# Cross-attention followed by a routed gated feed-forward layer

A Trainium2 kernel in raw Bass, and a series of changes to it. Each change is traced through the code, then its result is given.

Every engine runs the same program of turns, one batch item per turn, and each turn has 32 steps, one for each pair of 16 heads and 2 query tiles. From turn `LAG` (5) on, a turn also carries feed-forward work for a group of four earlier batch items, and `group_end` transposes `acc`, adds the residual held in `yt` and stores the result. `MISC` places 30 smaller tensor-engine jobs (transposes, projections, router logits) at fixed steps, alternating between the two `ps_m` banks. The sync engine moves data, the scalar engine does exponentials and copies, and the vector and pool engines do reductions, normalisation and the high/low splits that keep matmul precision. Ordering between engines comes from semaphores; a `Count` turns "the nth event of item b + d" into a semaphore value.

## The inputs

The reference program's inputs, by name, type and shape:

~~~text
x: float32 [16, 256, 256]
fside_BxSxS_0: float32 [16, 256, 256]
ctx_1024: float32 [16, 256, 256]
L0_xattn_Wq: float32 [256, 256]
L0_xattn_bq: float32 [256]
L0_xattn_Wk: float32 [256, 256]
L0_xattn_bk: float32 [256]
L0_xattn_Wv: float32 [256, 256]
L0_xattn_bv: float32 [256]
L0_xattn_Wp: float32 [256, 256]
L0_xattn_bp: float32 [256]
L0_ffn_w_router: float32 [256, 8]
L0_ffn_w_gating: float32 [256, 8]
L0_ffn_w_gate: float32 [8, 256, 1024]
L0_ffn_w_up: float32 [8, 256, 1024]
L0_ffn_w_down: float32 [8, 1024, 256]
~~~

## The kernel

This version passes the check below. Parts that the changes do not touch are left out, as marked.

~~~python
from contextlib import ExitStack
import concourse.bass as bass
from concourse import mybir
ALU = mybir.AluOpType
ACT = mybir.ActivationFunctionType
AX = mybir.AxisListType
F32 = mybir.dt.float32
F32R = mybir.dt.float32r
F16 = mybir.dt.float16
BF16 = mybir.dt.bfloat16
P = 128
SLOTS = 4
LN_EPS = 1e-5
CW_EPS = 1e-9
GATE_SCALE = 10.0
def kernel_body(nc, x, ctx1, ctx2, Wq, bq, Wk, bk, Wv, bv, Wp, bp, w_router, w_gating,
                              w_gate, w_up, w_down, out):
    B, N, D = x.shape
    E, _, F = w_gate.shape
    HD = 16
    H = D // HD
    QT = N // P
    KC = 4
    NK = KC * P
    DC = D // P
    STEPS = H * QT
    AHEAD = 12
    BEHIND = 5
    RING = 8
    PAIRS = H // 2
    HS = SLOTS * HD
    VW = 3 * HD + 1
    OCT = 8
    NOCT = STEPS // OCT
    DVE_LOW = (1, 3, 5, 7)
    SCALE = float(HD) ** -0.5
    T = B * N
    assert (N, D, H, B) == (256, 256, 16, 16) and F == 1024 and E == 8
    GB = 4
    GROUPS = B // GB
    LAG = GB + 1
    FC = 2
    UF = FC * P
    UPT = STEPS // GB
    UPE = F // UF
    EPT = UPT // UPE
    TURNS = GB * GROUPS
    assert EPT * GB == E
    d_x1 = nc.dram_tensor("d_x1", [T, D], F32, kind="Internal").ap()
    d_xh = nc.dram_tensor("d_xh", [P, DC, T], F32, kind="Internal").ap()
    d_xl = nc.dram_tensor("d_xl", [P, DC, T], F32, kind="Internal").ap()
    d_cw = nc.dram_tensor("d_cw", [E, T], F32, kind="Internal").ap()
    def rows(a):
        return a.rearrange("b (t p) d -> b p t d", p=P)
# ... lines 55 to 57 left out
    with ExitStack() as ctx:
        def sem(name):
            return ctx.enter_context(nc.semaphore(name))
        def sb(name, shape, dt=F32):
            return ctx.enter_context(nc.sbuf_tensor(name, shape, dt))
        def pb(name, shape, dt=F32):
            return ctx.enter_context(nc.psum_tensor(name, shape, dt))
        with ExitStack() as early:
            def raw(name, shape, dt=F32):
                return early.enter_context(nc.sbuf_tensor(name, shape, dt))
# ... lines 68 to 73 left out
        zeros = sb("zeros", [P, 4, 16])
        ident_r = sb("ident_r", [P, P], F32R)
        neg_half = sb("neg_half", [P, QT])
        wq_hi, wq_lo = sb("wq_hi", [P, DC, D], F32R), sb("wq_lo", [P, DC, D], F32R)
        wkv_hi, wkv_lo = sb("wkv_hi", [P, DC, 2 * D], F32R), sb("wkv_lo", [P, DC, 2 * D], F32R)
        wp_hi, wp_lo = sb("wp_hi", [P, DC, D], F32R), sb("wp_lo", [P, DC, D], F32R)
        wr = sb("wr", [P, DC, 2, 2 * E], F32R)
        brow = sb("brow", [2, 4, D], F32R)
        minus_one = sb("minus_one", [2, P], F32R)
        X = sb("X", [P, QT, D])
        st = sb("st", [P, QT, 6])
        mv = sb("mv", [P, QT, 6])
        ve = sb("ve", [P, QT])
        rstd = sb("rstd", [P, QT])
        XN = sb("XN", [P, QT, D])
# ... lines 89 to 91 left out
        QK = sb("QK", [P, QT, D])
        VF = sb("VF", [P, KC, D])
# ... lines 94 to 99 left out
        VS = sb("VS", [P, KC, H, VW], BF16)
# ... lines 101 to 104 left out
        ATT = sb("ATT", [P, QT, D])
        zT_hi, zT_lo = sb("zT_hi", [P, DC, N], F32R), sb("zT_lo", [P, DC, N], F32R)
        X1 = sb("X1", [P, QT, D])
        st2 = sb("st2", [P, QT, 6])
        mv2 = sb("mv2", [P, QT, 6])
        ve2 = sb("ve2", [P, QT])
        rstd2 = sb("rstd2", [P, QT])
        lgs = sb("lgs", [P, QT, 2 * E])
        lmax = sb("lmax", [P, QT, 2])
        ldif = sb("ldif", [P, QT, 2, E])
        lexp = sb("lexp", [P, QT, 2, E])
        lsum = sb("lsum", [P, QT, 2])
        cprod = sb("cprod", [P, QT, E])
        csum = sb("csum", [P, QT])
# ... lines 119 to 130 left out
        W = [dict(g=(sb(f"wg_hi{n}", [P, DC, UF], F32R), sb(f"wg_lo{n}", [P, DC, UF], F32R)),
# ... lines 132 to 142 left out
            def __init__(self, name, per):
                self.sem, self.per = sem(name), per
# ... lines 145 to 148 left out
        CHUNKS = FC * STEPS
# ... lines 150 to 176 left out
        avs_done = Count("avs_done", 4); rsum_done = Count("rsum_done", 4); att_done = Count("att_done", 4)
        aT_ps = Count("aT_ps", 1); aT_h = Count("aT_h", 1); aT_l = Count("aT_l", 1)
        o_ps = Count("o_ps", 1); x1_done = Count("x1_done", 1)
        st2_done = Count("st2_done", 2); mv2_done = Count("mv2_done", 5); ve2_done = Count("ve2_done", 1)
        rstd2_done = Count("rstd2_done", 1); x2_done = Count("x2_done", 2)
        x2T_ps = Count("x2T_ps", 1); x2T_h = Count("x2T_h", 1); x2T_l = Count("x2T_l", 1)
        lg_ps = Count("lg_ps", 1); lgs_done = Count("lgs_done", 1); lmax_done = Count("lmax_done", 1); ldif_done = Count("ldif_done", 1)
        lexp_done = Count("lexp_done", 2); lsum_done = Count("lsum_done", 1)
        cprod_done = Count("cprod_done", 1); csum_done = Count("csum_done", 2)
        cden_done = Count("cden_done", 1); crec_done = Count("crec_done", 1); cw_done = Count("cw_done", 1)
        cwT_ps = Count("cwT_ps", 1); cwT_done = Count("cwT_done", 1)
        LOOP_FROM = 2
        CONSTS = 12
        W_PARTS = 12
        class Turn:
            def __init__(self, b, low=None, attn=True):
                self.b, self.fixed = b, isinstance(b, int)
                self.low = b if self.fixed else low
                self.ffn, self.attn, self.last = self.low >= LAG, attn, self.fixed and b == LAG + TURNS - 1
            def has(self, d):
                return self.attn and (not self.fixed or 0 <= self.b + d < B)
            def wait(self, eng, count, d, nth):
                off = d * count.per + nth
                if self.fixed:
                    if self.b * count.per + off > 0:
                        eng.wait_ge(count.sem, self.b * count.per + off)
                else:
                    assert self.low * count.per + off > 0
                    eng.wait_ge(count.sem, self.b * count.per + off)
            def wait_ffn(self, eng, count, nth):
                self.wait(eng, count, -LAG, nth)
            def at(self, d):
                return bass.ds(self.b + d, 1)
        def turns(eng, body, first_weights=None, before_ffn=None, group_end=None):
            for b in range(-2, LOOP_FROM):
                body(Turn(b))
            if first_weights:
                first_weights()
            with eng.Fori(LOOP_FROM, LAG) as b:
                body(Turn(b, LOOP_FROM))
            if before_ffn:
                before_ffn()
            with eng.Fori(LAG, LAG + 2 * GB, GB) as first:
                with eng.Fori(first, first + GB) as b:
                    body(Turn(b.with_bounds(min_val=LAG, max_val=LAG + 2 * GB - 1), LAG))
                if group_end:
                    group_end(first, False)
            for b in range(LAG + 2 * GB, LAG + 3 * GB):
                body(Turn(b))
            if group_end:
                group_end(LAG + 2 * GB, False)
            with eng.Fori(LAG + 3 * GB, LAG + 4 * GB - 1) as b:
                body(Turn(b, LAG + 3 * GB, attn=False))
            body(Turn(LAG + 4 * GB - 1, attn=False))
            if group_end:
                group_end(LAG + 3 * GB, True)
        MISC = [(0, "qm", 1, 0, qm_done, 2), (1, "xT", 0, 1, xT_l, 1), (2, "kT", 7, 0, kT_done, 8),
                (3, "cT", 0, 1, cT_l, 1), (4, "qm", 2, 0, qm_done, 3), (5, "qT", 3, 0, qT_done, 4),
                (6, "q", 0, 1, q_done, 1), (8, "qm", 3, 0, qm_done, 4), (9, "aT", 0, -1, aT_l, 1),
                (10, "kv", 0, 1, v_done, 1), (11, "kv", 1, 1, v_done, 2), (12, "qm", 4, 0, qm_done, 5),
                (13, "o", 0, -1, x1_done, 1), (15, "qT", 0, 1, qT_done, 1), (16, "qm", 5, 0, qm_done, 6),
                (17, "kT", 0, 1, kT_done, 1), (18, "kT", 1, 1, kT_done, 2), (19, "kT", 2, 1, kT_done, 3),
                (20, "qm", 6, 0, qm_done, 7), (21, "kT", 3, 1, kT_done, 4), (22, "x2T", 0, -1, x2T_l, 1),
                (23, "qT", 1, 1, qT_done, 2), (24, "qm", 7, 0, qm_done, 8), (25, "lg", 0, -1, ldif_done, 1),
                (26, "kT", 4, 1, kT_done, 5), (27, "qT", 2, 1, qT_done, 3), (28, "qm", 0, 1, qm_done, 1),
                (29, "kT", 5, 1, kT_done, 6), (30, "kT", 6, 1, kT_done, 7), (31, "cwT", 0, -1, cwT_done, 1)]
        def misc(turn, step):
            for n, (s, name, k, d, _, _) in enumerate(MISC):
                if s == step and turn.has(d):
                    return n, name, k, d
            return None, None, None, None
# ... lines 248 to 250 left out
        def one_bank(turn, banks, i):
            return banks[0] if turn.ffn else banks[i % 2]
        def octet_bank(turn, o):
            return ps_a[:] if turn.ffn or o % 2 else ps_o[:].rearrange("p c n -> p (c n)")
        def wait_read_out(eng, turn, count, d, i):
            turn.wait(eng, count, d, i if turn.ffn else i - 1)
        def bank(n):
            return ps_m[n % 2]
        def wait_bank(eng, turn, n):
# ... lines 260 to 267 left out
            while m >= 0:
# ... lines 269 to 272 left out
                m -= 2
        def item_at(step, ahead):
            i = step + ahead
            return (i // STEPS, i % STEPS)
        V_AT = ((3, 5, 0), (0, 14, 1), (1, 22, 1), (2, 30, 1))
        def v_source(o):
            return VF[:, :, o * 4 * HD:(o + 1) * 4 * HD].rearrange("p c (h d) -> p c h d", d=HD)
        def v_rest():
            return vres[:].rearrange("p c (h d) -> p c h d", d=HD)
        def v_part(o, s):
            return VS[:, :, 4 * o:4 * o + 4, s * HD:(s + 1) * HD]
        def by_dve(i):
            return i % OCT in DVE_LOW
        def low_parts(i, dve):
            return sum(by_dve(j) == dve for j in range(i))
        def slots(stack, t, a, b, step):
            return stack[:, t * H:(t + QT) * H, a:b:step, :]
# ... lines 290 to 292 left out
        def heads(flat):
            return flat.rearrange("p t (h d) -> p (t h) d", d=HD)
# ... lines 295 to 299 left out
        def _(eng):
            for n, w in enumerate((Wq, Wk, Wv, Wp)):
                eng.dma_start(wraw[:, n], w.rearrange("(c p) n -> p c n", p=P)).then_inc(w_in, 16)
            eng.dma_start(rraw[:, :, 0:E], w_router.rearrange("(c p) n -> p c n", p=P)).then_inc(w_in, 16)
            eng.dma_start(rraw[:, :, E:2 * E], w_gating.rearrange("(c p) n -> p c n", p=P)).then_inc(w_in, 16)
            for n, v in enumerate((bq, bk, bv, bp)):
                eng.dma_start(braw[:, n], v.rearrange("(o n) -> o n", o=1).broadcast_to([2, D])).then_inc(w_in, 16)
            def one(v, turn, d):
                return v[turn.at(d)].rearrange("o p t d -> p (o t) d")
            def body(turn):
                for step in range(STEPS):
                    if step == 0 and turn.has(-1):
                        turn.wait(eng, x1_out, -2, 16)
                        turn.wait(eng, x2_done, -2, QT)
                        eng.dma_start(X1[:], one(x_v, turn, -1)).then_inc(xr_in.sem, 16)
                    if step == 3 and turn.has(2):
                        turn.wait(eng, xn_done, 1, QT)
                        eng.dma_start(X[:], one(x_v, turn, 2)).then_inc(x_in.sem, 16)
                    if step == 5 and turn.has(2):
                        turn.wait(eng, cT_ps, 1, 1)
                        eng.dma_start(C1[:], one(c1_v, turn, 2)).then_inc(c1_in.sem, 16)
                    if step == 8 and turn.has(1):
                        turn.wait(eng, v_3, 0, NOCT)
                        eng.dma_start(VF[:, QT:KC, :], one(c2_v, turn, 1)).then_inc(c2_in.sem, 16)
                    if step == 16 and turn.has(-1):
                        turn.wait(eng, x1_done, -1, 1)
                        eng.dma_start(x1_v[:, bass.ds((turn.b - 1) * QT, QT), :], X1[:]).then_inc(x1_out.sem, 16)
                    if step == 24 and turn.has(-1):
                        cols = bass.ds((turn.b - 1) * N, N)
                        turn.wait(eng, x2T_h, -1, 1)
                        eng.dma_start(d_xh[:, :, cols], zT_hi[:].bitcast(F32)).then_inc(x2_out.sem, 16)
                        turn.wait(eng, x2T_l, -1, 1)
                        eng.dma_start(d_xl[:, :, cols], zT_lo[:].bitcast(F32)).then_inc(x2_out.sem, 16)
                    if step == 31 and turn.has(-1):
                        turn.wait(eng, cwT_done, -1, 1)
                        eng.dma_start(d_cw[:, bass.ds((turn.b - 1) * N, N)], cwT[:]).then_inc(cw_out.sem, 16)
                    if turn.ffn:
                        ffn_loads(turn, step)
# ... lines 338 to 376 left out
            def first_weights():
                for n in range(3):
                    eng.wait_ge(wl_done.sem, n + 1)
                    load_weights(n, 0, 1)
            def before_ffn():
                for k in range(GB):
                    eng.wait_ge(x2_out.sem, 32 * (k + 1))
                    load_tokens(k, 0)
                for k in range(GB):
                    eng.wait_ge(cw_out.sem, 16 * (k + 1))
                    load_combine(k, 0, 0)
            def group_end(first, last):
                b0 = first - LAG
                normed = first + GB + 2
                eng.wait_ge(xn_done.sem, min(normed, B) * QT if isinstance(first, int) else normed * QT)
                for k in range(GB):
                    eng.wait_ge(x1_out.sem, b0 * 16 + 16 * (k + 1))
                    eng.dma_start(yt[k][:], x1_v[:, bass.ds((b0 + k) * QT, QT), :]).then_inc(x1t_in[k], 16)
                for k in range(GB):
                    eng.wait_ge(y_done, b0 + (k + 1))
                    eng.dma_start(out_v[:, bass.ds((b0 + k) * QT, QT), :], yt[k][:]).then_inc(y_out[k], 16)
                for k in range(GB):
                    eng.wait_ge(y_out[k], b0 * (16 // GB) + 16)
                    eng.nop(nofuse=True)
# ... lines 401 to 406 left out
        def _(pe):
# ... lines 408 to 410 left out
            def project(ps, col, width, a, t, w, bias=None):
                if bias is not None:
                    pe.matmul(ps[:, col:col + width], minus_one[:], brow[:, bias].rearrange("p b n -> p (b n)"),
                              start=True, stop=False)
                n = 0 if bias is None else 1
                last = n + 3 * DC - 1
                for act, wt in passes(a, w):
                    for c in range(DC):
                        mm = pe.matmul(ps[:, col:col + width], act[:, c, t * P:(t + 1) * P], wt[:, c, :],
                                       start=(n == 0), stop=(n == last))
                        n += 1
                return mm
# ... lines 423 to 430 left out
            def do_misc(turn, n, name, k, d):
                ps = bank(n)
                wait_bank(pe, turn, n)
                if name == "xT":
                    turn.wait(pe, xn_done, 1, QT)
                    transpose_in(ps, XN).then_inc(xT_ps.sem, 1)
                elif name == "cT":
# ... lines 438 to 448 left out
                elif name == "kT":
# ... lines 450 to 452 left out
                    for t in range(KC):
                        mm = pe.transpose(ps[:, t * P:(t + 1) * P].bitcast(F32R), stack_block(kstack, t, k),
                                          ident_r[:])
                    mm.then_inc(kT_ps.sem, 1)
                elif name == "qm":
                    pe.matmul(ps[:, 0:N], ident_r[:], QTs[:, k, :], start=True, stop=False)
                    turn.wait(pe, mq_l, d, k + 1)
                    for t in range(QT):
                        mm = pe.matmul(ps[:, t * P:(t + 1) * P], mq[k % 2][:, t, :], ident_r[:],
                                       start=False, stop=(t == QT - 1))
                    mm.then_inc(qm_ps.sem, 1)
                elif name == "qT":
                    if k == 0:
                        turn.wait(pe, qs_h, 1, 1)
                        turn.wait(pe, qs_l, 1, 1)
                    for pr in range(2):
                        for t in range(QT):
                            mm = pe.transpose(ps[:, pr * N + t * P:pr * N + (t + 1) * P].bitcast(F32R),
                                              stack_block(qstack, t, 2 * k + pr), ident_r[:])
                    mm.then_inc(qT_ps.sem, 1)
                elif name == "aT":
                    turn.wait(pe, att_done, -1, NOCT)
                    transpose_in(ps, ATT).then_inc(aT_ps.sem, 1)
                elif name == "o":
# ... lines 477 to 479 left out
                elif name == "x2T":
                    turn.wait(pe, x2_done, -1, QT)
                    transpose_in(ps, XN).then_inc(x2T_ps.sem, 1)
                elif name == "lg":
                    turn.wait(pe, x2T_h, -1, 1)
                    turn.wait(pe, x2T_l, -1, 1)
                    for t in range(QT):
                        col = t * 4 * E
                        for c in range(DC):
                            pe.matmul(ps[:, col:col + 4 * E], zT_hi[:, c, t * P:(t + 1) * P],
                                      wr[:, c].rearrange("p s e -> p (s e)"), start=(c == 0), stop=False)
                        for c in range(DC):
                            mm = pe.matmul(ps[:, col:col + 2 * E], zT_lo[:, c, t * P:(t + 1) * P], wr[:, c, 0, :],
                                           start=False, stop=(c == DC - 1))
                    mm.then_inc(lg_ps.sem, 1)
                elif name == "cwT":
                    turn.wait(pe, cw_done, -1, 1)
                    for t in range(QT):
                        mm = pe.transpose(ps[0:E, t * P:(t + 1) * P], cw[:, t, :], ident[:])
                    mm.then_inc(cwT_ps.sem, 1)
            def finish_misc(n, name):
                a, w, bias, count = {"q": ((xT_hi, xT_lo), (wq_hi, wq_lo), slice(0, 1), q_ps),
                                     "o": ((zT_hi, zT_lo), (wp_hi, wp_lo), slice(3, 4), o_ps)}[name]
                project(bank(n), D, D, a, 1, w, bias).then_inc(count.sem, 1)
            def gate_up(k, w, q):
                ff = slice(q * P, (q + 1) * P)
                for col, name in ((0, "g"), (N, "u")):
                    n = 0
                    for tok, wt in passes((xh, xl), w[name]):
                        for c in range(DC):
                            mm = pe.matmul(ps_gu[q][:, col:col + N], wt[:, c, ff], tok[:, c, k, :],
                                           start=(n == 0), stop=(n == 3 * DC - 1))
                            n += 1
                mm.then_inc(gu_ps.sem, 1)
            def gate_up_ahead(turn, step, q):
                if turn.last and step == STEPS - 1:
# ... lines 516 to 524 left out
            def down(turn, step, q):
# ... lines 526 to 531 left out
                for c in range(DC):
                    for n, (hid, wt) in enumerate(passes((h_hi[q], h_lo[q]), W[unit % 2]["d"])):
                        mm = pe.matmul(ps_o[:, c, :], wt[:, q, c * P:(c + 1) * P], hid[:],
                                       start=(q == 0 and c == 0 and n == 0),
                                       stop=(q == FC - 1 and c == DC - 1 and n == 2))
                mm.then_inc(d_ps.sem, 1)
            def before_ffn():
                pe.wait_ge(max_done.sem, LAG * STEPS + AHEAD)
                pe.wait_ge(exp_done.sem, LAG * STEPS)
                for count in (avs_done, rsum_done):
                    pe.wait_ge(count.sem, LAG * NOCT - 1)
                pe.wait_ge(wl_done.sem, 2)
                pe.wait_ge(xhl_in[0].sem, 32)
                for q in range(FC):
                    gate_up(0, W[0], q)
            def group_end(first, last):
                pe.wait_ge(acc_done.sem, (first - LAG) * STEPS + (GB * STEPS + 1))
                for k in range(GB):
                    if k:
                        pe.wait_ge(y_done, first - (LAG - k))
                    for t in range(QT):
                        for c in range(DC):
                            mm = pe.transpose(ps_o[:, t, c * P:(c + 1) * P], acc[:, c, k, t * P:(t + 1) * P], ident[:])
                    mm.then_inc(y_ps, 1)
                pe.wait_ge(y_done, first - (LAG - GB))
            pe.wait_ge(const_ready, CONSTS)
            pe.wait_ge(w_split, W_PARTS)
# ... lines 559 to 617 left out
        def _(act):
# ... lines 619 to 634 left out
            def weights_ahead(turn, step):
                unit, n = step // GB, step % GB
                if turn.ffn and n < 3 and not (turn.last and unit == UPT - 1):
                    turn.wait_ffn(act, fw_in[n], 16 * (unit + 2))
                    turn.wait_ffn(act, d_ps if n == 2 else gu_ps, unit * (FC * GB) + 1)
                    weights_high(W[(unit + 1) % 2], n)
            def first_weights():
                for n in range(3):
                    act.wait_ge(fw_in[n].sem, 16)
                    weights_high(W[0], n)
            def before_ffn():
                for q in range(FC):
                    act.wait_ge(gu_ps.sem, q + 1)
                    tanh_of(q)
                    act.wait_ge(hf_done.sem, q + 1)
                    high_of(q)
            def body(turn):
                for step in range(STEPS):
# ... lines 653 to 673 left out
                    if name == "qm":
                        turn.wait(act, qm_ps, d, k + 1)
                        turn.wait(act, t_ps, d, 4 * k - 4)
                        act.activation(QMs[k % 2][:], ps[:, 0:N], ACT.Copy).then_inc(qm_done.sem, 1)
                    if name == "kv":
                        turn.wait(act, kv_ps, 1, k + 1)
# ... lines 680 to 684 left out
                    if name == "qT":
                        turn.wait(act, qT_ps, d, k + 1)
                        turn.wait(act, qm_ps, d - 1, 2 * k + 2)
                        act.activation(QTs[:, 2 * k:2 * k + 2, :].rearrange("p r n -> p (r n)"), ps[:],
                                       ACT.Copy).then_inc(qT_done.sem, 1)
                    if name == "cwT":
                        turn.wait(act, cwT_ps, -1, 1)
# ... lines 692 to 708 left out
                    for o, at, d in V_AT:
                        if step == at and turn.has(d):
                            if o == 0:
                                turn.wait(act, v_done, d, QT)
                                turn.wait(act, c2_in, d, 16)
                            turn.wait(act, av_ps, d - 1, OCT * (o + 1))
                            act.activation(v_part(o, 0), v_source(o), ACT.Copy).then_inc(v_1.sem, 1)
                        if step == at + 1 and turn.has(d):
                            turn.wait(act, v_r, d, o + 1)
                            act.activation(v_part(o, 1), v_rest(), ACT.Copy).then_inc(v_2.sem, 1)
                    if step == 26 and turn.has(-1):
                        turn.wait(act, ldif_done, -1, 1)
                        turn.wait(act, cprod_done, -2, 1)
                        turn.wait(act, lsum_done, -2, 1)
# ... lines 723 to 733 left out
                    if turn.has(0):
                        i = step
                        turn.wait(act, t_ps, 0, i + 1)
                        turn.wait(act, av_ps, 0, (i - RING) // 2 * 2 + 2)
                        act.activation(Pt[i % RING][:], one_bank(turn, ps_t, i)[:], ACT.Exp).then_inc(exp_done.sem, 1)
            turns(act, body, first_weights, before_ffn)
        @block.vector
        def _(dve):
            dve.wait_ge(w_in, 16 * 10)
            dve.tensor_copy(bhi[:], braw[:]).then_inc(w_split, 1)
            parts = [(wq_hi[:], wq_lo[:], wraw[:, 0]), (wkv_hi[:, :, 0:D], wkv_lo[:, :, 0:D], wraw[:, 1]),
                     (wkv_hi[:, :, D:2 * D], wkv_lo[:, :, D:2 * D], wraw[:, 2]),
                     (wp_hi[:], wp_lo[:], wraw[:, 3]), (wr[:, :, 0, :], wr[:, :, 1, :], rraw[:])]
            for hi, _, raw in parts:
                dve.tensor_copy(hi, raw).then_inc(w_split, 1)
            for n, (hi, lo, raw) in enumerate(parts):
                dve.wait_ge(w_split, 2 + n)
                dve.tensor_tensor(lo, raw, hi.bitcast(F32), ALU.subtract).then_inc(w_split, 1)
            dve.wait_ge(const_ready, 8)
# ... lines 753 to 758 left out
            def gate_of(q):
                dve.scalar_tensor_tensor(out=hf[q][:], in0=hf[q][:], scalar=1.0, in1=ps_gu[q][:, 0:N],
                                         op0=ALU.add, op1=ALU.mult).then_inc(gate_done.sem, 1)
            def hidden_of(q):
                dve.tensor_tensor(hf[q][:], hf[q][:], ps_gu[q][:, N:2 * N], ALU.mult).then_inc(hf_done.sem, 1)
            def low_of(q):
                dve.tensor_tensor(h_lo[q][:], hf[q][:], h_hi[q][:].bitcast(F32), ALU.subtract).then_inc(hl_done.sem, 1)
            def ahead(turn, step, q, wait_for, work):
                if turn.ffn and not (turn.last and step == STEPS - 1):
                    turn.wait_ffn(dve, wait_for, FC * step + q + 1 + FC)
                    work(q)
# ... lines 770 to 778 left out
            def before_ffn():
                dve.sem_inc(wout_done.sem, 1)
                for q in range(FC):
                    dve.wait_ge(tanh_done.sem, q + 1)
                    gate_of(q)
                    dve.wait_ge(gate_done.sem, q + 1)
                    hidden_of(q)
                    dve.wait_ge(hh_done.sem, q + 1)
                    low_of(q)
            def group_end(first, last):
                for k in range(GB):
                    dve.wait_ge(y_ps, first - (LAG - k - 1))
                    dve.wait_ge(x1t_in[k], (first - LAG) * (16 // GB) + 16)
                    dve.tensor_tensor(yt[k][:], ps_o[:], yt[k][:], ALU.add).then_inc(y_done, 1)
            def norm_stats(turn, d, at, step, src, src_in, stt, m, v, st_c, mv_c, ve_c, rs_c):
                if step == at:
                    turn.wait(dve, src_in, d, src_in.per)
                    turn.wait(dve, rs_c, d - 1, 1)
                    for t in range(QT):
                        dve.bn_stats(stt[:, t, :], src[:, t, :]).then_inc(st_c.sem, 1)
                if step == at + 1:
                    turn.wait(dve, st_c, d, QT)
                    dve.tensor_tensor(m[:, :, 2:4], stt[:, :, 1:3], stt[:, :, 4:6], ALU.add).then_inc(mv_c.sem, 1)
                    dve.tensor_tensor(m[:, :, 1], stt[:, :, 1], stt[:, :, 4], ALU.subtract).then_inc(mv_c.sem, 1)
                    turn.wait(dve, mv_c, d, 2)
                    dve.tensor_scalar(m[:, :, 0], m[:, :, 2], 0.5, None, ALU.mult).then_inc(mv_c.sem, 1)
                    dve.tensor_scalar(m[:, :, 4], m[:, :, 3], 1.0 / D, LN_EPS, ALU.mult, ALU.add).then_inc(mv_c.sem, 1)
                    dve.scalar_tensor_tensor(out=m[:, :, 5], in0=m[:, :, 1], scalar=0.25, in1=m[:, :, 1],
                                             op0=ALU.mult, op1=ALU.mult).then_inc(mv_c.sem, 1)
                if step == at + 2:
                    turn.wait(dve, mv_c, d, 5)
                    dve.tensor_tensor(v[:], m[:, :, 4], m[:, :, 5], ALU.add).then_inc(ve_c.sem, 1)
            def router_weights(turn, step):
                if not turn.has(-1):
                    return
                if step == 27:
                    turn.wait(dve, lexp_done, -1, 2)
                    dve.tensor_reduce(lsum[:], lexp[:], AX.X, ALU.add).then_inc(lsum_done.sem, 1)
                    dve.tensor_tensor(cprod[:], lexp[:, :, 0, :], lexp[:, :, 1, :],
                                      ALU.mult).then_inc(cprod_done.sem, 1)
                if step == 28:
                    turn.wait(dve, lsum_done, -1, 1)
                    dve.scalar_tensor_tensor(out=css[:], in0=lsum[:, :, 0], scalar=CW_EPS, in1=lsum[:, :, 1],
                                             op0=ALU.mult, op1=ALU.mult).then_inc(csum_done.sem, 1)
                    turn.wait(dve, cprod_done, -1, 1)
                    dve.tensor_reduce(csum[:], cprod[:], AX.X, ALU.add).then_inc(csum_done.sem, 1)
                if step == 29:
                    turn.wait(dve, csum_done, -1, 2)
                    dve.tensor_tensor(cden[:], css[:], csum[:], ALU.add).then_inc(cden_done.sem, 1)
                    turn.wait(dve, cden_done, -1, 1)
                    dve.reciprocal(crec[:], cden[:]).then_inc(crec_done.sem, 1)
                if step == 30:
                    turn.wait(dve, crec_done, -1, 1)
                    turn.wait(dve, cwT_ps, -2, 1)
                    dve.tensor_tensor(cw[:], cprod[:], crec[:].unsqueeze(2).broadcast_to([P, QT, E]),
                                      ALU.mult).then_inc(cw_done.sem, 1)
            def normalise(turn, d, src, m, r, dst, done):
                for t in range(QT):
                    dve.tensor_scalar(dst[:, t, :], src[:, t, :], m[:, t, 0:1], r[:, t:t + 1],
                                      ALU.subtract, ALU.mult).then_inc(done.sem, 1)
            def body(turn):
                for step in range(STEPS):
# ... lines 841 to 847 left out
                    if turn.has(d) and i % OCT == OCT - 1:
                        o = i // OCT
                        a = octet_bank(turn, o)[:, 0:OCT * VW].rearrange("p (i w) -> p i w", w=VW)
                        turn.wait(dve, av_ps, d, i + 1)
                        turn.wait(dve, att_done, d, o)
                        dve.tensor_reduce(avs[:], a[:, :, 0:3 * HD].rearrange("p i (s d) -> p i d s", d=HD),
                                          AX.X, ALU.add).then_inc(avs_done.sem, 1)
                        dve.reciprocal(rsum[:], a[:, :, 3 * HD]).then_inc(rsum_done.sem, 1)
                    d, i = item_at(step, -BEHIND - 2)
                    if turn.has(d) and i % OCT == OCT - 1:
                        o = i // OCT
                        if o == 0:
                            turn.wait(dve, aT_ps, d - 1, 1)
                        turn.wait(dve, avs_done, d, o + 1)
                        turn.wait(dve, rsum_done, d, o + 1)
                        dve.tensor_tensor(
                            ATT[:, :, o * 4 * HD:(o + 1) * 4 * HD].rearrange("p t (h d) -> p h t d", d=HD),
                            avs[:].rearrange("p (h t) d -> p h t d", t=QT),
                            rsum[:].rearrange("p (h t) -> p h t", t=QT).unsqueeze(3).broadcast_to([P, OCT // QT, QT, HD]),
                            ALU.mult).then_inc(att_done.sem, 1)
                    ahead(turn, step, 0, gate_done, hidden_of)
                    d, i = item_at(step, AHEAD)
                    if turn.has(d):
                        turn.wait(dve, s_ps, d, i + 1)
                        if i % 4 == 0:
                            turn.wait(dve, mq_l, d, i // 4 - 1)
                        dve.tensor_reduce(negmax[:, (i // 4) % 2, i % 4:i % 4 + 1], one_bank(turn, ps_s, i)[:], AX.X, ALU.max,
                                          negate=True).then_inc(max_done.sem, 1)
                    ahead(turn, step, 1, tanh_done, gate_of)
                    d, i = item_at(step, -1)
                    if turn.has(d) and by_dve(i):
                        turn.wait(dve, exp_done, d, i + 1)
                        slot = i % RING
                        dve.tensor_tensor(Pt_lo[slot][:], Pt[slot][:], Pt[slot][:].bitcast(BF16)[:, 1::2],
                                          ALU.subtract).then_inc(lo_dve.sem, 1)
                    ahead(turn, step, 1, gate_done, hidden_of)
                    ahead(turn, step, 0, hh_done, low_of)
                    n, name, k, d = misc(turn, step)
                    ps = bank(n) if name else None
                    if name in ("xT", "cT", "aT", "x2T"):
                        d, hi, lo, hi_c, lo_c, used = {
                            "xT": (1, xT_hi, xT_lo, xT_h, xT_l, (q_ps, 1)),
                            "cT": (1, cT_hi, cT_lo, cT_h, cT_l, (kv_ps, QT)),
# ... lines 891 to 898 left out
                    if name2 == "o":
                        turn.wait(dve, o_ps, -1, 1)
                        turn.wait(dve, xr_in, -1, 16)
                        dve.tensor_tensor(X1[:], bank(n2)[:].rearrange("p (t n) -> p t n", n=D), X1[:],
                                          ALU.add).then_inc(x1_done.sem, 1)
                    if step == 19 and turn.has(-1):
                        turn.wait(dve, rstd2_done, -1, 1)
                        if turn.has(1):
                            turn.wait(dve, xT_ps, 1, 1)
                        else:
                            turn.wait(dve, x2T_ps, -2, 1)
                        normalise(turn, -1, X1, mv2, rstd2, XN, x2_done)
                    if name == "lg":
                        parts = ps[:, 0:QT * 4 * E].rearrange("p (t s e) -> p t s e", t=QT, s=2)
                        lg = lgs[:].rearrange("p t (g e) -> p t g e", g=2)
                        turn.wait(dve, lg_ps, -1, 1)
                        dve.tensor_reduce(lgs[:], parts.rearrange("p t s e -> p t e s"), AX.X, ALU.add).then_inc(lgs_done.sem, 1)
                        turn.wait(dve, lgs_done, -1, 1)
                        dve.tensor_reduce(lmax[:], lg, AX.X, ALU.max).then_inc(lmax_done.sem, 1)
                        turn.wait(dve, lmax_done, -1, 1)
                        turn.wait(dve, lexp_done, -2, 2)
                        dve.tensor_tensor(ldif[:], lg, lmax[:].unsqueeze(3).broadcast_to([P, QT, 2, E]),
                                          ALU.subtract).then_inc(ldif_done.sem, 1)
                    if step == 29 and turn.has(2):
                        turn.wait(dve, rstd_done, 2, 1)
                        turn.wait(dve, xT_ps, 1, 1)
                        if turn.has(-1):
# ... lines 926 to 931 left out
        def _(pool):
            pool.memset(ident[:], 0.0).then_inc(const_ready, 1)
            pool.memset(neg_half[:], -0.5).then_inc(const_ready, 1)
            pool.memset(zeros[:], 0.0).then_inc(const_ready, 1)
            pool.memset(minus_one[:].bitcast(F32), -1.0).then_inc(const_ready, 1)
            pool.memset(VS[:, :, :, 3 * HD:VW], 1.0).then_inc(const_ready, 1)
            pool.memset(kstack[:, :, 3, 2:HD].bitcast(F32), 0.0).then_inc(const_ready, 1)
            pool.memset(kstack[:, :, 3, 0:2].bitcast(F32), 1.0).then_inc(const_ready, 1)
            pool.wait_ge(const_ready, 1)
# ... lines 941 to 945 left out
            def weights_low(w, n):
                hi, lo = w["gud"[n]]
                pool.tensor_tensor(lo[:], raw_weights(n), hi[:].bitcast(F32), ALU.subtract).then_inc(wl_done.sem, 1)
            def weights_ahead(turn, step):
                unit, n = step // GB, step % GB
                if turn.ffn and n < 3 and not (turn.last and unit == UPT - 1):
                    turn.wait_ffn(pool, wh_done, (unit + 1) * 3 + n + 1)
                    weights_low(W[(unit + 1) % 2], n)
            def add_output(turn, step):
                if turn.ffn:
                    part = acc[:, :, step % GB, :]
                    turn.wait_ffn(pool, wout_done, step + 2)
                    turn.wait_ffn(pool, acc_done, step + 1)
                    pool.tensor_tensor(part, part, wout[:], ALU.add).then_inc(acc_done.sem, 1)
            def zero_acc(first, transposed):
                zero = zeros[:, 0:1, 0:1].broadcast_to([P, DC, N])
                for k in range(GB):
                    if transposed:
                        pool.wait_ge(y_ps, first - (LAG + GB - 1 - k))
                    pool.tensor_tensor(acc[:, :, k, :], zero, zero, ALU.add).then_inc(acc_zero, 1)
                pool.wait_ge(acc_zero, first - (LAG - GB))
            def first_weights():
                for n in range(3):
                    pool.wait_ge(wh_done.sem, n + 1)
                    weights_low(W[0], n)
            def before_ffn():
                pool.sem_inc(acc_done.sem, 1)
                zero_acc(LAG, False)
            def group_end(first, last):
                if not last:
                    zero_acc(first + GB, True)
            pool.wait_ge(const_ready, CONSTS)
            def body(turn):
                for step in range(STEPS):
                    d, i = item_at(step, AHEAD - 1)
                    if turn.has(d) and i % 4 == 3:
                        pair = i // 4
# ... lines 983 to 986 left out
                        pool.tensor_tensor(cols[:, :, :, 3 * HD], nm,
                                           zeros[:, 0, 0:4].rearrange("p (h t) -> p h t", t=QT),
                                           ALU.add).then_inc(mq_h.sem, 1)
                        turn.wait(pool, mq_h, d, pair + 1)
                        pool.tensor_tensor(cols[:, :, :, 3 * HD + 1], nm, cols[:, :, :, 3 * HD].bitcast(F32),
                                           ALU.subtract).then_inc(mq_l.sem, 1)
                    if step == 17 and turn.has(-1):
                        turn.wait(pool, ve2_done, -1, 1)
                        turn.wait(pool, x2_done, -2, QT)
                        pool.tensor_tensor(rstd2[:], ve2[:], neg_half[:], ALU.pow).then_inc(rstd2_done.sem, 1)
                    if step == 26 and turn.has(2):
                        turn.wait(pool, ve_done, 2, 1)
                        turn.wait(pool, xn_done, 1, QT)
                        pool.tensor_tensor(rstd[:], ve[:], neg_half[:], ALU.pow).then_inc(rstd_done.sem, 1)
                    d, i = item_at(step, -1)
                    if turn.has(d) and not by_dve(i):
                        turn.wait(pool, exp_done, d, i + 1)
                        slot = i % RING
                        pool.tensor_tensor(Pt_lo[slot][:], Pt[slot][:], Pt[slot][:].bitcast(BF16)[:, 1::2],
                                           ALU.subtract).then_inc(lo_pool.sem, 1)
# ... lines 1007 to 1021 left out
                                           ALU.subtract).then_inc(ks_l.sem, 1)
                    if step == 13 and turn.has(1):
                        turn.wait(pool, ms_h, 1, 1)
                        pool.tensor_tensor(slots(kstack, QT, 1, 2, 1)[:, :, 0, :], heads(VF[:, QT:KC, :]),
                                           slots(kstack, QT, 0, 1, 1)[:, :, 0, :].bitcast(F32),
                                           ALU.subtract).then_inc(ms_l.sem, 1)
                    weights_ahead(turn, step)
                    add_output(turn, step)
            turns(pool, body, first_weights, before_ffn, group_end)
_INS = ["x", "fside_BxSxS_0", "ctx_1024", "L0_xattn_Wq", "L0_xattn_bq", "L0_xattn_Wk", "L0_xattn_bk", "L0_xattn_Wv",
        "L0_xattn_bv", "L0_xattn_Wp", "L0_xattn_bp", "L0_ffn_w_router", "L0_ffn_w_gating", "L0_ffn_w_gate",
        "L0_ffn_w_up", "L0_ffn_w_down"]
_OUTS = [((16, 256, 256), "float32")]
def kernel(**inputs):
# ... lines 1036 to 1041 left out
    for name in _INS:
        a = _np.ascontiguousarray(inputs[name])
        arrays[f"in_{name}_dram"] = a
        args.append(nc.dram_tensor(f"in_{name}_dram", a.shape, _mybir.dt.from_np(a.dtype), kind="ExternalInput").ap())
    for i, (shape, dtype) in enumerate(_OUTS):
        dt = _mybir.dt.from_np(_np.dtype(dtype))
        args.append(nc.dram_tensor(f"out_{i}_dram", shape, dt, kind="ExternalOutput").ap())
# ... lines 1049 to 1053 left out
~~~

## The check

Each version is built for the chip and then run in the instruction-level simulator with its race detector on. The run must end, and the outputs must be finite and agree with the reference within bounds. A version can fail by a data race (a PSUM bank conflict among them), a semaphore race, a deadlock, NaN or inf, wrong values, a read of memory that it has not written, or a refusal by the build. The simulator fills memory that was never written with NaN and refuses most reads of bytes that still belong to an earlier tile.

## Change 1, to the kernel above

~~~diff
--- before.py
+++ after.py
@@ -236,8 +236,8 @@
                 (10, "kv", 0, 1, v_done, 1), (11, "kv", 1, 1, v_done, 2), (12, "qm", 4, 0, qm_done, 5),
                 (13, "o", 0, -1, x1_done, 1), (15, "qT", 0, 1, qT_done, 1), (16, "qm", 5, 0, qm_done, 6),
                 (17, "kT", 0, 1, kT_done, 1), (18, "kT", 1, 1, kT_done, 2), (19, "kT", 2, 1, kT_done, 3),
-                (20, "qm", 6, 0, qm_done, 7), (21, "kT", 3, 1, kT_done, 4), (22, "x2T", 0, -1, x2T_l, 1),
-                (23, "qT", 1, 1, qT_done, 2), (24, "qm", 7, 0, qm_done, 8), (25, "lg", 0, -1, ldif_done, 1),
+                (20, "qm", 6, 0, qm_done, 7), (21, "kT", 3, 1, kT_done, 4), (22, "qT", 1, 1, qT_done, 2),
+                (23, "x2T", 0, -1, x2T_l, 1), (24, "qm", 7, 0, qm_done, 8), (25, "lg", 0, -1, ldif_done, 1),
                 (26, "kT", 4, 1, kT_done, 5), (27, "qT", 2, 1, qT_done, 3), (28, "qm", 0, 1, qm_done, 1),
                 (29, "kT", 5, 1, kT_done, 6), (30, "kT", 6, 1, kT_done, 7), (31, "cwT", 0, -1, cwT_done, 1)]
         def misc(turn, step):
@@ -957,11 +957,9 @@
                     turn.wait_ffn(pool, wout_done, step + 2)
                     turn.wait_ffn(pool, acc_done, step + 1)
                     pool.tensor_tensor(part, part, wout[:], ALU.add).then_inc(acc_done.sem, 1)
-            def zero_acc(first, transposed):
+            def zero_acc(first):
                 zero = zeros[:, 0:1, 0:1].broadcast_to([P, DC, N])
                 for k in range(GB):
-                    if transposed:
-                        pool.wait_ge(y_ps, first - (LAG + GB - 1 - k))
                     pool.tensor_tensor(acc[:, :, k, :], zero, zero, ALU.add).then_inc(acc_zero, 1)
                 pool.wait_ge(acc_zero, first - (LAG - GB))
             def first_weights():
@@ -970,10 +968,11 @@
                     weights_low(W[0], n)
             def before_ffn():
                 pool.sem_inc(acc_done.sem, 1)
-                zero_acc(LAG, False)
+                zero_acc(LAG)
             def group_end(first, last):
                 if not last:
-                    zero_acc(first + GB, True)
+                    pool.wait_ge(y_ps, first - (LAG - GB))
+                    zero_acc(first + GB)
             pool.wait_ge(const_ready, CONSTS)
             def body(turn):
                 for step in range(STEPS):
@@ -990,14 +989,6 @@
                         turn.wait(pool, mq_h, d, pair + 1)
                         pool.tensor_tensor(cols[:, :, :, 3 * HD + 1], nm, cols[:, :, :, 3 * HD].bitcast(F32),
                                            ALU.subtract).then_inc(mq_l.sem, 1)
-                    if step == 17 and turn.has(-1):
-                        turn.wait(pool, ve2_done, -1, 1)
-                        turn.wait(pool, x2_done, -2, QT)
-                        pool.tensor_tensor(rstd2[:], ve2[:], neg_half[:], ALU.pow).then_inc(rstd2_done.sem, 1)
-                    if step == 26 and turn.has(2):
-                        turn.wait(pool, ve_done, 2, 1)
-                        turn.wait(pool, xn_done, 1, QT)
-                        pool.tensor_tensor(rstd[:], ve[:], neg_half[:], ALU.pow).then_inc(rstd_done.sem, 1)
                     d, i = item_at(step, -1)
                     if turn.has(d) and not by_dve(i):
                         turn.wait(pool, exp_done, d, i + 1)
@@ -1025,6 +1016,14 @@
                         pool.tensor_tensor(slots(kstack, QT, 1, 2, 1)[:, :, 0, :], heads(VF[:, QT:KC, :]),
                                            slots(kstack, QT, 0, 1, 1)[:, :, 0, :].bitcast(F32),
                                            ALU.subtract).then_inc(ms_l.sem, 1)
+                    if step == 18 and turn.has(-1):
+                        turn.wait(pool, ve2_done, -1, 1)
+                        turn.wait(pool, x2_done, -2, QT)
+                        pool.tensor_tensor(rstd2[:], ve2[:], neg_half[:], ALU.pow).then_inc(rstd2_done.sem, 1)
+                    if step == 26 and turn.has(2):
+                        turn.wait(pool, ve_done, 2, 1)
+                        turn.wait(pool, xn_done, 1, QT)
+                        pool.tensor_tensor(rstd[:], ve[:], neg_half[:], ALU.pow).then_inc(rstd_done.sem, 1)
                     weights_ahead(turn, step)
                     add_output(turn, step)
             turns(pool, body, first_weights, before_ffn, group_end)
~~~

The change swaps `x2T` with a `qT` item, replaces the per-tile `y_ps` waits in `zero_acc` by one wait, and moves the pool's `rstd2` and `rstd` work later. Two things are to be checked: whether the single `y_ps` wait covers every transpose that reads `acc` before zeroing, and whether `rstd2_done` from step 18 reaches `normalise` at step 19 without a circular wait.

The tensor engine's `group_end` closes each of its four passes with `mm.then_inc(y_ps, 1)`, so groups with `first` 5, 9 and 13 leave `y_ps` at 4, 8 and 12. The pool's wait, `first - (LAG - GB)`, asks for 4, 8 and 12. The Trainium skill's page "TensorE: Matmul & The Clock Gate" says matmuls complete in program order, so all sixteen transposes of `acc` are over before the first zero is written. Those passes need `acc_done`, already given by the pool's adds, and `y_done` from the vector engine; the waiting pool owes them nothing.

At step 18 of the first feed-forward turn, `rstd2` stands behind step 17's `add_output`, which waits for `wout_done` 19: one from `sem_inc` and one for each of steps 0 to 17. Step 18's own `add_output` comes after the block. Its other waits are `ve2_done`, which the kernel above already awaits earlier, at the pool's step 17, so its chain asks the pool for nothing later, and `x2_done` at -2, the previous turn. None needs the `normalise` at step 19, so `rstd2_done` arrives. The `x2T` item, now at step 23, still follows that step.

Verdict: it passes the check.

Result: the version passed the check.

## Change 2, to the kernel above

~~~diff
--- before.py
+++ after.py
@@ -77,7 +77,7 @@
         wq_hi, wq_lo = sb("wq_hi", [P, DC, D], F32R), sb("wq_lo", [P, DC, D], F32R)
         wkv_hi, wkv_lo = sb("wkv_hi", [P, DC, 2 * D], F32R), sb("wkv_lo", [P, DC, 2 * D], F32R)
         wp_hi, wp_lo = sb("wp_hi", [P, DC, D], F32R), sb("wp_lo", [P, DC, D], F32R)
-        wr = sb("wr", [P, DC, 2, 2 * E], F32R)
+        wr_hi, wr_lo = sb("wr_hi", [P, DC, 2 * E], F32R), sb("wr_lo", [P, DC, 2 * E], F32R)
         brow = sb("brow", [2, 4, D], F32R)
         minus_one = sb("minus_one", [2, P], F32R)
         X = sb("X", [P, QT, D])
@@ -109,7 +109,6 @@
         mv2 = sb("mv2", [P, QT, 6])
         ve2 = sb("ve2", [P, QT])
         rstd2 = sb("rstd2", [P, QT])
-        lgs = sb("lgs", [P, QT, 2 * E])
         lmax = sb("lmax", [P, QT, 2])
         ldif = sb("ldif", [P, QT, 2, E])
         lexp = sb("lexp", [P, QT, 2, E])
@@ -180,7 +179,7 @@
         st2_done = Count("st2_done", 2); mv2_done = Count("mv2_done", 5); ve2_done = Count("ve2_done", 1)
         rstd2_done = Count("rstd2_done", 1); x2_done = Count("x2_done", 2)
         x2T_ps = Count("x2T_ps", 1); x2T_h = Count("x2T_h", 1); x2T_l = Count("x2T_l", 1)
-        lg_ps = Count("lg_ps", 1); lgs_done = Count("lgs_done", 1); lmax_done = Count("lmax_done", 1); ldif_done = Count("ldif_done", 1)
+        lg_ps = Count("lg_ps", 1); lmax_done = Count("lmax_done", 1); ldif_done = Count("ldif_done", 1)
         lexp_done = Count("lexp_done", 2); lsum_done = Count("lsum_done", 1)
         cprod_done = Count("cprod_done", 1); csum_done = Count("csum_done", 2)
         cden_done = Count("cden_done", 1); crec_done = Count("crec_done", 1); cw_done = Count("cw_done", 1)
@@ -484,13 +483,7 @@
                     turn.wait(pe, x2T_h, -1, 1)
                     turn.wait(pe, x2T_l, -1, 1)
                     for t in range(QT):
-                        col = t * 4 * E
-                        for c in range(DC):
-                            pe.matmul(ps[:, col:col + 4 * E], zT_hi[:, c, t * P:(t + 1) * P],
-                                      wr[:, c].rearrange("p s e -> p (s e)"), start=(c == 0), stop=False)
-                        for c in range(DC):
-                            mm = pe.matmul(ps[:, col:col + 2 * E], zT_lo[:, c, t * P:(t + 1) * P], wr[:, c, 0, :],
-                                           start=False, stop=(c == DC - 1))
+                        mm = project(ps, t * 2 * E, 2 * E, (zT_hi, zT_lo), t, (wr_hi, wr_lo))
                     mm.then_inc(lg_ps.sem, 1)
                 elif name == "cwT":
                     turn.wait(pe, cw_done, -1, 1)
@@ -743,7 +736,7 @@
             dve.tensor_copy(bhi[:], braw[:]).then_inc(w_split, 1)
             parts = [(wq_hi[:], wq_lo[:], wraw[:, 0]), (wkv_hi[:, :, 0:D], wkv_lo[:, :, 0:D], wraw[:, 1]),
                      (wkv_hi[:, :, D:2 * D], wkv_lo[:, :, D:2 * D], wraw[:, 2]),
-                     (wp_hi[:], wp_lo[:], wraw[:, 3]), (wr[:, :, 0, :], wr[:, :, 1, :], rraw[:])]
+                     (wp_hi[:], wp_lo[:], wraw[:, 3]), (wr_hi[:], wr_lo[:], rraw[:])]
             for hi, _, raw in parts:
                 dve.tensor_copy(hi, raw).then_inc(w_split, 1)
             for n, (hi, lo, raw) in enumerate(parts):
@@ -909,11 +902,8 @@
                             turn.wait(dve, x2T_ps, -2, 1)
                         normalise(turn, -1, X1, mv2, rstd2, XN, x2_done)
                     if name == "lg":
-                        parts = ps[:, 0:QT * 4 * E].rearrange("p (t s e) -> p t s e", t=QT, s=2)
-                        lg = lgs[:].rearrange("p t (g e) -> p t g e", g=2)
+                        lg = ps[:, 0:QT * 2 * E].rearrange("p (t g e) -> p t g e", t=QT, g=2)
                         turn.wait(dve, lg_ps, -1, 1)
-                        dve.tensor_reduce(lgs[:], parts.rearrange("p t s e -> p t e s"), AX.X, ALU.add).then_inc(lgs_done.sem, 1)
-                        turn.wait(dve, lgs_done, -1, 1)
                         dve.tensor_reduce(lmax[:], lg, AX.X, ALU.max).then_inc(lmax_done.sem, 1)
                         turn.wait(dve, lmax_done, -1, 1)
                         turn.wait(dve, lexp_done, -2, 2)
~~~

The change splits `wr` into `wr_hi` and `wr_lo`, computes the router logits with `project`, and reads them from PSUM without `lgs`. Two things are to be checked: whether the second `project` group's `start` in the shared bank leaves the first group's finished sums intact, and whether that `ps_m` bank stays unreused until the `lmax` and `ldif` reads end.

For tile t, `project` writes columns `t * 2 * E` onward: 0 to 15 for tile 0 and 16 to 31 for tile 1. Without a bias n starts at 0, so the first of six matmuls has `start=True` and the sixth has `stop=True`. Tile 0's six are all issued before tile 1's first. That first one clears the accumulate bits of the shared bank, but the Trainium skill's page "PSUM — Partial Sum Buffer" says the data stays. Nothing accumulates onto tile 0 afterwards, so its sums stand, and columns 0 to 31 hold both tiles' complete logits, as the view `p (t g e) -> p t g e` expects.

The `lg` entry is index 23 of `MISC`, so its bank is `ps_m[1]`; the next item there is index 25, `qT` at step 27. Each item calls `wait_bank(pe, turn, n)` before its matmuls, and the `lg` entry names `ldif_done, 1` as its release. The subtraction into `ldif` waits for `lmax_done` and is the later of the two PSUM reads, so `ldif_done` means both reads have ended.

Verdict: it passes the check.

Result: the version passed the check.

## Change 3, to the kernel above

~~~diff
--- before.py
+++ after.py
@@ -909,11 +909,8 @@
                             turn.wait(dve, x2T_ps, -2, 1)
                         normalise(turn, -1, X1, mv2, rstd2, XN, x2_done)
                     if name == "lg":
-                        parts = ps[:, 0:QT * 4 * E].rearrange("p (t s e) -> p t s e", t=QT, s=2)
-                        lg = lgs[:].rearrange("p t (g e) -> p t g e", g=2)
+                        lg = ps[:, 0:QT * 2 * E].rearrange("p (t g e) -> p t g e", t=QT, g=2)
                         turn.wait(dve, lg_ps, -1, 1)
-                        dve.tensor_reduce(lgs[:], parts.rearrange("p t s e -> p t e s"), AX.X, ALU.add).then_inc(lgs_done.sem, 1)
-                        turn.wait(dve, lgs_done, -1, 1)
                         dve.tensor_reduce(lmax[:], lg, AX.X, ALU.max).then_inc(lmax_done.sem, 1)
                         turn.wait(dve, lmax_done, -1, 1)
                         turn.wait(dve, lexp_done, -2, 2)
~~~

The change drops the vector engine's reduction into `lgs` and takes `lmax` and `ldif` directly from the first `QT * 2 * E` columns of the PSUM bank. Two things are to be checked: whether those columns hold the complete logits of both token tiles as the `lg` matmuls lay them out, and whether the bank is held until `ldif_done`.

The tensor engine's `lg` branch still uses `col = t * 4 * E` with E = 8, so tile 0 owns columns 0 to 31 and tile 1 owns 32 to 63. Within each, the first 16 columns sum `zT_hi` and `zT_lo` against the high router weights. The other 16 hold `zT_hi` against `wr[:, c, 1]`, the remainder left by rounding the weights. The logits are the sum of the two blocks.

The new view takes `ps[:, 0:QT * 2 * E]`, columns 0 to 31, and splits them as `(t g e)`. Index t = 1 is therefore columns 16 to 31: tile 0's small correction, while tile 1's logits in columns 32 to 63 are never read. For tokens 128 to 255 of every batch item, `ldif` is close to 0 for all experts, so `lexp`, `cprod` and `cw` come out nearly uniform and mix the experts wrongly. Tile 0 merely loses its correction.

The bank itself is held: the `lg` entry's release is `ldif_done, 1`, and the `ldif` subtraction follows `lmax_done`. The ordering is right and the values are wrong.

Verdict: it gives wrong values.

Result: the version gave wrong values.

~~~text
output 0 (16, 256, 256): relative error 3.041e-01 (under 2e-2 is asked for); farthest at (0, 248, 122): -0.8183075785636902 for -3.6269075870513916
~~~
